# Self-loops of the adjacency strips: added by the Vector engine in SBUF instead of by a TensorE matmul, with the strip store moved one group later

A Trainium2 kernel in raw Bass, reviewed for correctness before it was run.

## The reference

~~~python
import numpy as np
import jax
import jax.numpy as jnp
def _softmax(x, axis=-1):
    return jax.nn.softmax(x, axis=axis)
def _gelu(x):
    return jax.nn.gelu(x, approximate=True)
def _silu(x):
    return jax.nn.silu(x)
def _sigmoid(x):
    return jax.nn.sigmoid(x)
def _layernorm(x, axis=-1, eps=1e-05):
    m = jnp.mean(x, axis=axis, keepdims=True)
    v = jnp.var(x, axis=axis, keepdims=True)
    return (x - m) / jnp.sqrt(v + eps)
def _scatter_add(tgt, idx, src, axis=0):
    return tgt.at[idx].add(src)
def _segment_sum(src, seg, n):
    return jax.ops.segment_sum(src, seg, n)
kernel_name = 'mk_gnn_preln_d2_gnn_r16_4d0414'
def setup_inputs(seed: int=0):
    np.random.seed(seed)
    _w = jnp.asarray
    def _rec_inputs():
        import jax
        import jax.numpy as jnp
        _gk = jax.random.key(seed)
        x = -0.000202 + 1 * jax.random.normal(jax.random.fold_in(_gk, 1), (6250, 128), jnp.float32)
        src = jax.random.randint(jax.random.fold_in(_gk, 2), (200000,), 0, 6250, jnp.int32)
        dst = jax.random.randint(jax.random.fold_in(_gk, 3), (200000,), 0, 6250, jnp.int32)
        _o = jnp.argsort(dst, stable=True)
        src = src[_o]
        dst = dst[_o]
        return (x, src, dst)
    x, src, dst = _rec_inputs()
    def _L0_gnn_setup():
        import jax, jax.numpy as jnp
        import numpy as np
        N, E = (3125, 50000)
        IN_F, OUT_F, H = (128, 128, 10)
        DH = 13
        def _layer_norm(x, w, b):
            mu = jnp.mean(x, axis=-1, keepdims=True)
            var = jnp.var(x, axis=-1, keepdims=True)
            return (x - mu) * jax.lax.rsqrt(var + 1e-05) * w + b
        key = jax.random.key(seed)
        ks = jax.random.split(key, 12)
        s = 0.05
        return {'h': jax.random.normal(ks[0], (N, IN_F), jnp.float32), 'src': jax.random.randint(ks[1], (E,), 0, N, jnp.int32), 'dst': jax.random.randint(ks[2], (E,), 0, N, jnp.int32), 'ln1_w': jnp.ones((IN_F,), jnp.float32), 'ln1_b': jnp.zeros((IN_F,), jnp.float32), 'W_att': jax.random.normal(ks[3], (IN_F, H * DH), jnp.float32) * s, 'hr_w': jax.random.normal(ks[4], (H * DH, OUT_F), jnp.float32) * s, 'hr_b': jnp.zeros((OUT_F,), jnp.float32), 'in_w': jnp.ones((OUT_F,), jnp.float32), 'in_b': jnp.zeros((OUT_F,), jnp.float32), 'w1': jax.random.normal(ks[5], (OUT_F, 4 * OUT_F), jnp.float32) * s, 'b1': jnp.zeros((4 * OUT_F,), jnp.float32), 'w2': jax.random.normal(ks[6], (4 * OUT_F, OUT_F), jnp.float32) * s, 'b2': jnp.zeros((OUT_F,), jnp.float32)}
    _L0_gnn_all = _L0_gnn_setup()
    _L0_gnn_in = {k: v for k, v in _L0_gnn_all.items() if k in ('ln1_w', 'ln1_b', 'W_att', 'hr_w', 'hr_b', 'in_w', 'in_b', 'w1', 'b1', 'w2', 'b2')}
    del _L0_gnn_all
    def _L1_gnn_setup():
        import jax, jax.numpy as jnp
        import numpy as np
        N_NODES = 6250
        N_EDGES = 37500
        D = 128
        EPS = 1e-05
        def _gcn_conv(x, src, dst, W, b, n_nodes):
            h = x @ W
            loops = jnp.arange(n_nodes, dtype=src.dtype)
            s = jnp.concatenate([src, loops])
            d = jnp.concatenate([dst, loops])
            deg = jax.ops.segment_sum(jnp.ones_like(d, dtype=h.dtype), d, num_segments=n_nodes)
            dis = jnp.where(deg > 0, jax.lax.rsqrt(deg), 0.0)
            norm = dis[s] * dis[d]
            msg = h[s] * norm[:, None]
            out = jax.ops.segment_sum(msg, d, num_segments=n_nodes)
            return out + b
        def _batch_norm(x, gamma, beta):
            mean = jnp.mean(x, axis=0)
            var = jnp.mean(jnp.square(x - mean), axis=0)
            return (x - mean) * jax.lax.rsqrt(var + EPS) * gamma + beta
        key = jax.random.key(seed)
        ks = jax.random.split(key, 16)
        glorot = lambda k, i, o: jax.random.normal(k, (i, o), jnp.float32) * np.sqrt(2.0 / (i + o))
        return {'x': jax.random.normal(ks[0], (N_NODES, D), jnp.float32), 'edge_src': jax.random.randint(ks[1], (N_EDGES,), 0, N_NODES, jnp.int32), 'edge_dst': jax.random.randint(ks[2], (N_EDGES,), 0, N_NODES, jnp.int32), 'W1': glorot(ks[3], D, D), 'b1': jnp.zeros((D,), jnp.float32), 'g1': jnp.ones((D,), jnp.float32), 'be1': jnp.zeros((D,), jnp.float32), 'W2': glorot(ks[4], D, D), 'b2': jnp.zeros((D,), jnp.float32), 'g2': jnp.ones((D,), jnp.float32), 'be2': jnp.zeros((D,), jnp.float32), 'W3': glorot(ks[5], D, D), 'b3': jnp.zeros((D,), jnp.float32)}
    _L1_gnn_all = _L1_gnn_setup()
    _L1_gnn_in = {k: v for k, v in _L1_gnn_all.items() if k in ('W1', 'b1', 'g1', 'be1', 'W2', 'b2', 'g2', 'be2', 'W3', 'b3')}
    del _L1_gnn_all
    return {'x': x, 'src': src, 'dst': dst, 'L0_gnn_ln1_w': _L0_gnn_in['ln1_w'], 'L0_gnn_ln1_b': _L0_gnn_in['ln1_b'], 'L0_gnn_W_att': _L0_gnn_in['W_att'], 'L0_gnn_hr_w': _L0_gnn_in['hr_w'], 'L0_gnn_hr_b': _L0_gnn_in['hr_b'], 'L0_gnn_in_w': _L0_gnn_in['in_w'], 'L0_gnn_in_b': _L0_gnn_in['in_b'], 'L0_gnn_w1': _L0_gnn_in['w1'], 'L0_gnn_b1': _L0_gnn_in['b1'], 'L0_gnn_w2': _L0_gnn_in['w2'], 'L0_gnn_b2': _L0_gnn_in['b2'], 'L1_gnn_W1': _L1_gnn_in['W1'], 'L1_gnn_b1': _L1_gnn_in['b1'], 'L1_gnn_g1': _L1_gnn_in['g1'], 'L1_gnn_be1': _L1_gnn_in['be1'], 'L1_gnn_W2': _L1_gnn_in['W2'], 'L1_gnn_b2': _L1_gnn_in['b2'], 'L1_gnn_g2': _L1_gnn_in['g2'], 'L1_gnn_be2': _L1_gnn_in['be2'], 'L1_gnn_W3': _L1_gnn_in['W3'], 'L1_gnn_b3': _L1_gnn_in['b3']}
def reference(x, src, dst, L0_gnn_ln1_w, L0_gnn_ln1_b, L0_gnn_W_att, L0_gnn_hr_w, L0_gnn_hr_b, L0_gnn_in_w, L0_gnn_in_b, L0_gnn_w1, L0_gnn_b1, L0_gnn_w2, L0_gnn_b2, L1_gnn_W1, L1_gnn_b1, L1_gnn_g1, L1_gnn_be1, L1_gnn_W2, L1_gnn_b2, L1_gnn_g2, L1_gnn_be2, L1_gnn_W3, L1_gnn_b3):
    import jax
    import jax.numpy as jnp
    def _L0_gnn_ref(h, src, dst, ln1_w, ln1_b, W_att, hr_w, hr_b, in_w, in_b, w1, b1, w2, b2):
        import jax, jax.numpy as jnp
        import numpy as np
        N, E = (3125, 50000)
        IN_F, OUT_F, H = (128, 128, 10)
        DH = 13
        def _layer_norm(x, w, b):
            mu = jnp.mean(x, axis=-1, keepdims=True)
            var = jnp.var(x, axis=-1, keepdims=True)
            return (x - mu) * jax.lax.rsqrt(var + 1e-05) * w + b
        n = h.shape[0]
        hn = _layer_norm(h, ln1_w, ln1_b)
        h_skip = hn
        ft = (hn @ W_att).reshape(n, H, DH)
        ft_s = ft[src]
        ft_d = ft[dst]
        scores = jnp.einsum('ehd,ehd->eh', ft_s, ft_d) / jnp.sqrt(jnp.float32(DH))
        m = jax.ops.segment_max(scores, dst, num_segments=n)
        ex = jnp.exp(scores - m[dst])
        z = jax.ops.segment_sum(ex, dst, num_segments=n)
        a = ex / z[dst]
        agg = jax.ops.segment_sum(ft_s * a[:, :, None], dst, num_segments=n)
        out = jax.nn.elu(agg)
        out = out.reshape(n, H * DH) @ hr_w + hr_b
        out = out + h_skip
        out = _layer_norm(out, in_w, in_b)
        skip2 = out
        out = jax.nn.elu(out @ w1 + b1)
        out = jax.nn.elu(out @ w2 + b2)
        return out + skip2
    def _L1_gnn_ref(x, edge_src, edge_dst, W1, b1, g1, be1, W2, b2, g2, be2, W3, b3):
        import jax, jax.numpy as jnp
        import numpy as np
        N_NODES = 6250
        N_EDGES = 37500
        D = 128
        EPS = 1e-05
        def _gcn_conv(x, src, dst, W, b, n_nodes):
            h = x @ W
            loops = jnp.arange(n_nodes, dtype=src.dtype)
            s = jnp.concatenate([src, loops])
            d = jnp.concatenate([dst, loops])
            deg = jax.ops.segment_sum(jnp.ones_like(d, dtype=h.dtype), d, num_segments=n_nodes)
            dis = jnp.where(deg > 0, jax.lax.rsqrt(deg), 0.0)
            norm = dis[s] * dis[d]
            msg = h[s] * norm[:, None]
            out = jax.ops.segment_sum(msg, d, num_segments=n_nodes)
            return out + b
        def _batch_norm(x, gamma, beta):
            mean = jnp.mean(x, axis=0)
            var = jnp.mean(jnp.square(x - mean), axis=0)
            return (x - mean) * jax.lax.rsqrt(var + EPS) * gamma + beta
        n = x.shape[0]
        h = _gcn_conv(x, edge_src, edge_dst, W1, b1, n)
        h = jax.nn.relu(_batch_norm(h, g1, be1))
        h = _gcn_conv(h, edge_src, edge_dst, W2, b2, n)
        h = jax.nn.relu(_batch_norm(h, g2, be2))
        h = jax.nn.relu(_gcn_conv(h, edge_src, edge_dst, W3, b3, n))
        h = _gcn_conv(h, edge_src, edge_dst, W3, b3, n)
        return h
    h = jnp.maximum(_layernorm(x, axis=-1), 0.0)
    x = x + _L0_gnn_ref(h, src, dst, L0_gnn_ln1_w, L0_gnn_ln1_b, L0_gnn_W_att, L0_gnn_hr_w, L0_gnn_hr_b, L0_gnn_in_w, L0_gnn_in_b, L0_gnn_w1, L0_gnn_b1, L0_gnn_w2, L0_gnn_b2)
    h = jnp.maximum(_layernorm(x, axis=-1), 0.0)
    x = x + _L1_gnn_ref(h, src, dst, L1_gnn_W1, L1_gnn_b1, L1_gnn_g1, L1_gnn_be1, L1_gnn_W2, L1_gnn_b2, L1_gnn_g2, L1_gnn_be2, L1_gnn_W3, L1_gnn_b3)
    return x
_drawn_inputs = setup_inputs
def setup_inputs(seed=0):
    import zlib
    import numpy as np
    out = dict(_drawn_inputs(seed))
    spreads = {'L0_gnn_ln1_w': (1.0, 0.2),
     'L0_gnn_ln1_b': (0.0, 0.1),
     'L0_gnn_hr_b': (0.0, 0.1),
     'L0_gnn_in_w': (1.0, 0.2),
     'L0_gnn_in_b': (0.0, 0.1),
     'L0_gnn_b1': (0.0, 0.1),
     'L0_gnn_b2': (0.0, 0.1),
     'L1_gnn_b1': (0.0, 0.8),
     'L1_gnn_g1': (1.0, 0.6),
     'L1_gnn_be1': (0.0, 0.8),
     'L1_gnn_b2': (0.0, 0.8),
     'L1_gnn_g2': (1.0, 0.575),
     'L1_gnn_be2': (0.0, 0.648),
     'L1_gnn_b3': (0.0, 0.1)}
    factors = {'L1_gnn_W1': 8.0, 'L1_gnn_W2': 7.198}
    for name, (base, spread) in spreads.items():
        noise = np.random.default_rng([zlib.crc32(name.encode()), seed]).standard_normal(out[name].shape)
        drawn = base * np.exp(spread * noise) if base else spread * noise
        out[name] = jnp.asarray(drawn.astype(out[name].dtype))
    for name, factor in factors.items():
        out[name] = (out[name] * factor).astype(out[name].dtype)
    return out
~~~

## The kernel before

This version passed the check below.

Parts that the change does not touch are left out, as marked.

~~~python
import concourse.bass as bass
from concourse import mybir
from concourse.alu_op_type import AluOpType as ALU
from contextlib import ExitStack
F32 = mybir.dt.float32
BF16 = mybir.dt.bfloat16
FP16 = mybir.dt.float16
I32 = mybir.dt.int32
ACT = mybir.ActivationFunctionType
AX = mybir.AxisListType
ds = bass.ds
P = 128
D = 128
N = 6250
E = 200000
NT = -(-N // P)
NP = NT * P
N_LAST = N - (NT - 1) * P
H, DH = 10, 13
HD = H * DH
BATCH = 7
NB = NT // BATCH
BW = BATCH * D
GC = 8
GE = GC * P
NG = -(-E // GE)
EP = NG * GE
EJ = EP // P
SUB = 32
NS = NP // SUB
HALF = 4
NA = SUB // HALF
NH = NP // HALF
SC = 2
SW = SC * P
STRIP = NT * SUB
KEYS = NT * HALF
KSTEP = 256
TC = 35
TW = TC * P
COARSE = 56
FRONT = 16
EX = -(-(E + TW) // (16 * P)) * 16 * P
EXJ = EX // P
NOWHERE = NP
TAB = NP + P
NEG = -1.0e38
EPS = 1e-5
FORCE_GENERAL = 0.5
UN = 4
GRP = 512
NGR = NP // GRP
SPG = GRP // SUB
TILES = ((0, 2), (2, 5), (7, 7), (14, 7), (21, 7), (28, 7), (35, 7), (42, 7))
NW = len(TILES)
CHUNKS = [(0, 16), (16, 16), (32, 17)]
CMAX = 17
GH = NG // 2
WD = 64
MID = WD // 2
WA = HD + H + 1
BACK = 8
FAINT = 1.0e-26
BELOW = 4
BLOCKS = -(-NH // P)
CQ = ((0, 393), (393, 392), (785, 392), (1177, 392))
def gnn_program(nc, t):
    out = t["out"]
    dram = lambda name, shape, dt: nc.dram_tensor(name, shape, dt).ap()
# ... lines 70 to 82 left out
    with top:
        def sb(name, shape, dt, on=top):
            return on.enter_context(nc.sbuf_tensor(name, shape, dt))
        def pb(name, shape, dt, on):
            return on.enter_context(nc.psum_tensor(name, shape, dt))
        held = []
        def sem(name):
            held.append(nc.alloc_semaphore(name))
# ... lines 91 to 136 left out
        g["cv_bet"] = sb("cv_bet", [D, 2], F32)
        g["cv_cnt0"] = sb("cv_cnt0", [P, SPG, CMAX * SUB], BF16)
        g["dis_row"] = sb("dis_row", [P, NP], F32)
        with ExitStack() as mid:
# ... lines 141 to 157 left out
def prelude(nc, t, sb, pb, sem, g, ln_batch):
    dst_pad, src_pad, edge_key, ft_tab, row_tab, agg_tab, hnT_dram = (g[k] for k in (
        "dst_pad", "src_pad", "edge_key", "ft_tab", "row_tab", "agg_tab", "hnT_dram"))
    x_sb, ident, ident_bf, ones, eps, irr_part, src_all, sched, shared, spots, key_cols, low_cols = (
        g[k] for k in ("x_sb", "ident", "ident_bf", "ones", "eps", "irr_part", "src_all", "sched", "shared", "spots",
                       "key_cols", "low_cols"))
    J = EJ // COARSE
    FULL = E // EJ
    REST = E - FULL * EJ
    GREST = E - (NG - 1) * GE
    MANY = FULL // 16 * 16
    GMANY = GH // 16 * 16
    EK = EX - EP
    PAD_KEY = float((NOWHERE >> 2) * (KSTEP - HALF) + NOWHERE)
    with ExitStack() as c:
# ... lines 173 to 178 left out
        src_s = sb("src_s", [P, EJ], I32, c)
        nxt = sb("nxt", [P, 1], I32, c)
        strip_of = sb("strip_of", [P, EJ], I32, c)
        falls = strip_of[:].bitcast(F32)
# ... lines 183 to 235 left out
        CYCLES = range(-2, NB + 1)
        there = lambda i: 0 <= i < NB
        pair = lambda i: [b for b in (2 * i - 2, 2 * i - 1) if 0 <= b < BLOCKS]
        in_block = lambda b: min(P, NH - b * P)
        tiles = lambda i: slice(i * BATCH, (i + 1) * BATCH)
        wide = [P, BATCH, D]
        def wait(engine, semaphore, value):
# ... lines 243 to 258 left out
        def _(pool):
            link = Chain(pool, s["pool_chain"])
            nc.gpsimd.memset(fill_no[:], NOWHERE)
            nc.gpsimd.memset(fill_zero[:], 0)
            nc.gpsimd.iota(thr[:], [[HALF, NH + 1]], base=0, channel_multiplier=0,
                           allow_small_or_imprecise_dtypes=True).then_inc(s["pool_const"], 1)
            nc.gpsimd.memset(fill_neg[:], -1)
# ... lines 266 to 273 left out
            nc.gpsimd.iota(strip_no[:], [[KSTEP, P]], base=0, channel_multiplier=0, allow_small_or_imprecise_dtypes=True)
            nc.gpsimd.tensor_copy(ident_bf[:], ident[:]).then_inc(s["pool_const"], 1)
            pool.wait_ge(s["by_src_in"], 96)
            nc.gpsimd.tensor_copy(src_f[:], by_src[:]).then_inc(s["src_f"], 1)
# ... lines 278 to 296 left out
        def _(sp):
            sp.wait_ge(s["pool_const"], 1)
            load_edges(sp, dst_s, t["dst"], fill_no, s["dst_in"])
            sp.dma_start(w_att[:], t["L0_gnn_W_att"]).then_inc(s["w_in"], 16)
            with nc.allow_non_contiguous_dma(reason="vectors, one value per partition"):
                sp.dma_start(lnw[:], t["L0_gnn_ln1_w"].rearrange("(d a) -> d a", a=1)).then_inc(s["w_in"], 16)
                sp.dma_start(lnb[:], t["L0_gnn_ln1_b"].rearrange("(d a) -> d a", a=1)).then_inc(s["w_in"], 16)
# ... lines 304 to 349 left out
        def _(dve):
# ... lines 351 to 381 left out
            def key_columns(b):
                m = in_block(b)
                to = key_cols[:, b * P // NA:(b * P + m) // NA].rearrange("p g a c -> p c (g a)")
                turned_keys = block_ps[b % 2][:, 0:SC * m].rearrange("p (c n) -> p c n", c=SC)
                dve.wait_ge(s["keys_turned"], b + 1)
                nc.vector.scalar_tensor_tensor(to, turned_keys, -float(KSTEP * P * b),
                                               strip_no[:, 0:m].unsqueeze(1).to_broadcast([P, SC, m]), ALU.add, ALU.subtract
                                               ).then_inc(s["key_cols_made"], 1)
            def counts():
# ... lines 391 to 404 left out
            def edge_keys():
# ... lines 406 to 408 left out
                link(nc.vector.tensor_scalar(src_s[:], src_s[:], P - 1, None, ALU.bitwise_and))
                link(nc.vector.scalar_tensor_tensor(kf, strip_of[:], float(KSTEP - HALF), dst_s[:], ALU.mult, ALU.add))
                nc.vector.tensor_copy(keys[:, :, 1], src_s[:])
                nc.vector.scalar_tensor_tensor(keys[:, :, 0], hi, float(HALF), kf, ALU.mult, ALU.add
                                               ).then_inc(s["keys_made"], 1)
                dve.wait_ge(s["keys_made"], 1)
# ... lines 415 to 467 left out
            def find_falls():
                nc.vector.tensor_tensor(falls[:, 0:EJ - 1], dst_s[:, 0:EJ - 1], dst_s[:, 1:EJ], ALU.is_gt)
                link(nc.vector.tensor_tensor(falls[:, EJ - 1:EJ], dst_s[:, EJ - 1:EJ], nxt[:], ALU.is_gt))
                nc.vector.tensor_reduce(falls_n[:], falls, AX.X, ALU.add).then_inc(s["falls_made"], 1)
            def oddities():
# ... lines 473 to 518 left out
        def _(act):
# ... lines 520 to 522 left out
            load_groups(act, by_dst, t["dst"], fill_no, s["by_dst_in"])
            with nc.allow_non_contiguous_dma(reason="first and last destination of every group, and of every row"):
                of_group = t["dst"][0:(NG - 1) * GE].rearrange("(g e) -> e g", e=GE)
                act.dma_start(lasts[0:1, 0:NG - 1], of_group[GE - 1:GE, :]).then_inc(s["ends_in"], 16)
                act.dma_start(bases[0:1, 0:NG - 1], of_group[0:1, :]).then_inc(s["ends_in"], 16)
                act.dma_start(nxt[0:FULL - 1, :], t["dst"][EJ:FULL * EJ].rearrange("(p j) -> p j", j=EJ)[:, 0:1]
                              ).then_inc(s["ends_in"], 16)
            act.dma_start(lasts[0:1, NG - 1:NG], t["dst"][E - 1:E].rearrange("(a b) -> a b", a=1)).then_inc(s["ends_in"], 16)
            act.dma_start(bases[0:1, NG - 1:NG], t["dst"][(NG - 1) * GE:(NG - 1) * GE + 1].rearrange("(a b) -> a b", a=1)
                          ).then_inc(s["ends_in"], 16)
            act.dma_start(nxt[FULL - 1:FULL, :], t["dst"][FULL * EJ:FULL * EJ + 1].rearrange("(a b) -> a b", a=1)
                          ).then_inc(s["ends_in"], 16)
            act.dma_start(nxt[FULL:FULL + 1, :], fill_no[0:1, 0:1]).then_inc(s["ends_in"], 16)
            act.wait_ge(s["filled"], 1)
            def root(i, ln, var, used, done):
# ... lines 538 to 568 left out
            def low_columns(b):
                m = in_block(b)
                to = low_cols[:, b * P // NA:(b * P + m) // NA].rearrange("p g a c -> p c (g a)")
                act.wait_ge(s["key_cols_made"], b + 1)
                nc.scalar.copy(to, block_ps[b % 2][:, SC * m:2 * SC * m].rearrange("p (c n) -> p c n", c=SC)
                               ).then_inc(s["low_cols_made"], 1)
            for i in CYCLES:
# ... lines 576 to 592 left out
        def _(pe):
# ... lines 594 to 637 left out
            def turn_keys(b):
# ... lines 639 to 641 left out
                for f in range(2):
                    for k in range(SC):
                        at = (f * SC + k) * m
                        last = nc.tensor.transpose(block_ps[b % 2][:, at:at + m],
                                                   key_rows[0:m, b % BELOW, k * P:(k + 1) * P, f], ident[0:m, 0:m])
# ... lines 647 to 665 left out
def attention(nc, t, sb, pb, sem, g):
    ft_tab, row_tab, agg_tab, adj, sched, src_all, shared, ident, ident_bf, spots, key_cols, low_cols = (g[k] for k in (
        "ft_tab", "row_tab", "agg_tab", "adj", "sched", "src_all", "shared", "ident", "ident_bf", "spots", "key_cols",
        "low_cols"))
    hr_w, hr_3, in_w, in_b, w1, b1, w2, b2 = (g[k] for k in ("hr_w", "hr_3", "in_w", "in_b", "w1", "b1", "w2", "b2"))
    R3 = HD + 1 - P
    WEIGHTS_AT = 2 * UN
    LD = 6
    FU = 6
    OU = 5
    SU = 3
    LAG = 3
    QS = 2
    QC = QS * SC
    HC = GC // 2
    RS = float(DH) ** -0.5
    EX_AT = 256
    with ExitStack() as c:
        win = sb("win", [P, UN, HD], F32, c)
        rows = sb("rows", [5, UN, 512], FP16, c)
        low = sb("low", [P, 2, NA * SC - LD], F32, c)
        fts = [sb(f"fts{u}", [P, GC, HD], F32, c) for u in range(FU)]
        ohdT = sb("ohdT", [P, UN, 512], F32, c)
        oh = sb("oh", [P, OU, HC, 2, WD], F32, c)
        prod = sb("prod", [P, GC, HD], F32, c)
        score = sb("score", [P, SU, GC * H + 1], F32, c)
        most = sb("most", [1, 2], F32, c)
        signs = sb("signs", [1, 2], F32, c)
        shift = sb("shift", [P, 2, 2], F32, c)
        fade = sb("fade", [WD, 2, 2], F32, c)
        move = sb("move", [WD, 2, 2], F32, c)
        terms = sb("terms", [P, 2, GC, WA], F32, c)
        res = sb("res", [WD, UN, WA], F32, c)
        iota_sb = sb("iota_sb", [P, KEYS + P], F32, c)
        own = sb("own", [SUB, NA, 2 * KEYS], BF16, c)
        own_low = sb("own_low", [SUB, 2 * P - SUB], BF16, c)
        lo_iota = sb("lo_iota", [P, P], FP16, c)
        ohk = sb("ohk", [P, 2, NA * SC, KEYS], BF16, c)
        ohl = sb("ohl", [P, 2, NA * SC, P], BF16, c)
        dist_l = sb("dist_l", [P, NA * SC - LD, P], BF16, c)
        strip = sb("strip", [P, 2, NT, NA, HALF], BF16, c)
        iota_ps = pb("iota_ps", [P, 512], F32, c)
        adj_ps = [pb(f"adj_ps{q}", [P, 512], F32, c) for q in range(2)]
        ftd_ps = pb("ftd_ps", [P, 2, 512], F32, c)
        near_ps = pb("near_ps", [P, 512], F32, c)
        agg_ps = pb("agg_ps", [P, 512], F32, c)
        most_ps = pb("most_ps", [P, 512], F32, c)
        iotas = sem("iotas")
        consts = sem("consts")
        rest_zero, weights_in = sem("rest_zero"), sem("weights_in")
        own_made = sem("own_made")
        win_in = [sem(f"win_in{u}") for u in range(UN)]
        rows_in = [sem(f"rows_in{h}") for h in range(2)]
        gathered = [sem(f"gathered{u}") for u in range(FU)]
        strip_out = [sem(f"strip_out{u}") for u in range(2)]
        (agg_out, keys_done, dist_l_done, ohl_done, adj_done, strip_done, near_done, ohdT_done, close_done,
         oh_done, ftd_done, prod_done, score_done, top_done, turned, most_done, spread, shift_done, exp_done,
         fade_done, moves_done, lows_done, kept_done, terms_done, agg_done, res_done) = (
            sem("at_" + s) for s in (
                "agg_out", "keys_done", "dist_l_done", "ohl_done", "adj_done", "strip_done", "near_done",
                "ohdT_done", "close_done", "oh_done", "ftd_done", "prod_done", "score_done", "top_done",
                "turned", "most_done", "spread", "shift_done", "exp_done", "fade_done", "moves_done", "lows_done", "kept_done", "terms_done",
                "agg_done", "res_done"))
        block = c.enter_context(nc.Block())
        class Group:
            def __init__(self, n):
                self.n, self.j, self.u, self.s = n, n // UN, n % UN, n % 2
                self.f, self.o, self.c = n % FU, n % OU, n % SU
            def at(self, d):
                return Group(self.n + d)
            def exists(self):
                return 0 <= self.n < NG
            def after(self, d):
# ... lines 739 to 745 left out
        def _(sp):
# ... lines 747 to 752 left out
            def node_weights():
                for to, at in ((hr_w[:], t["L0_gnn_hr_w"][0:P, :]), (w1[:], t["L0_gnn_w1"]),
                               (in_w[:], row_bc(t["L0_gnn_in_w"])), (in_b[:], row_bc(t["L0_gnn_in_b"])),
                               (w2[:], t["L0_gnn_w2"].rearrange("(f p) d -> p f d", p=P))):
                    sp.dma_start(to, at).then_inc(weights_in, 16)
                with nc.allow_non_contiguous_dma(reason="a bias, one value per partition"):
                    sp.dma_start(b1[:], t["L0_gnn_b1"].rearrange("(f p) -> p f", p=P)).then_inc(weights_in, 16)
                    sp.dma_start(b2[:], t["L0_gnn_b2"].rearrange("(p a) -> p a", a=1)).then_inc(weights_in, 16)
# ... lines 761 to 788 left out
            for u in range(2):
                sp.wait_ge(strip_out[u], 16 * (NG // 2))
        @block.gpsimd
        def _(pool):
            nc.gpsimd.iota(iota_sb[:, 0:KEYS], [[1, KEYS]], base=0, channel_multiplier=0,
                           allow_small_or_imprecise_dtypes=True)
            nc.gpsimd.iota(iota_sb[:, KEYS:KEYS + P], [[1, P]], base=0, channel_multiplier=0,
                           allow_small_or_imprecise_dtypes=True)
            nc.gpsimd.iota(lo_iota[:], [[1, P]], base=0, channel_multiplier=0, allow_small_or_imprecise_dtypes=True
                           ).then_inc(iotas, 1)
            for n in range(NG):
                u = n % FU
                if n >= FU:
                    pool.wait_ge(terms_done, n - FU + 1)
                for k in range(GC):
                    if k == HC and n >= LAG + 1:
                        pool.wait_ge(shift_done, n - LAG)
                    nc.gpsimd.indirect_dma_start(fts[u][:, k, :], None, ft_tab[:, :],
                                                 bass.IndirectOffsetOnAxis(src_all[:, n, k:k + 1], 0)
                                                 ).then_inc(gathered[u], 16)
        @block.vector
        def _(dve):
            nc.vector.memset(score[:, 0, GC * H:GC * H + 1], NEG).then_inc(consts, 1)
            nc.vector.memset(signs[:, 0:1], -RS).then_inc(consts, 1)
            nc.vector.memset(signs[:, 1:2], RS).then_inc(consts, 1)
            nc.vector.memset(rows[:], 1.0).then_inc(consts, 1)
            nc.vector.memset(fade[:], 1.0).then_inc(consts, 1)
            nc.vector.memset(own[:], 0.0).then_inc(own_made, 1)
            nc.vector.memset(own_low[:], 0.0).then_inc(own_made, 1)
            nc.vector.memset(hr_3[:], 0.0).then_inc(rest_zero, 1)
            dve.wait_ge(own_made, 2)
            nc.vector.tensor_copy(own[:, :, KEYS:KEYS + HALF], ident_bf[0:SUB, 0:SUB].rearrange("p (a d) -> p a d", d=HALF)
                                  ).then_inc(own_made, 1)
            nc.vector.tensor_copy(own_low[:, P - SUB:P], ident_bf[0:SUB, 0:SUB]).then_inc(own_made, 1)
            for s in range(2):
                nc.vector.memset(terms[:, s, :, WA - 1:WA], 1.0).then_inc(consts, 1)
            dve.wait_ge(iotas, 1)
            nc.vector.tensor_copy(iota_ps[:, 0:KEYS + P], iota_sb[:]).then_inc(consts, 1)
            dve.wait_ge(consts, 8)
            key_no, lo_no = iota_ps[:, 0:KEYS], iota_ps[:, KEYS:KEYS + P]
            def columns(table, k):
                return table[:, k.n].rearrange("p a c -> p (a c)")
            def low_one_hots(k):
                if k.after(2):
                    dve.wait_ge(adj_done, 4 * (k.n - 1))
                nc.vector.tensor_tensor(ohl[:, k.s, 0:LD, :], lo_no.unsqueeze(1).to_broadcast([P, LD, P]),
                                        columns(low_cols, k)[:, 0:LD].unsqueeze(2).to_broadcast([P, LD, P]), ALU.is_equal)
            def key_one_hots(k, q):
                at = slice(q * QC, (q + 1) * QC)
                nc.vector.tensor_tensor(ohk[:, k.s, at, :], key_no.unsqueeze(1).to_broadcast([P, QC, KEYS]),
                                        columns(key_cols, k)[:, at].unsqueeze(2).to_broadcast([P, QC, KEYS]), ALU.is_equal
                                        ).then_inc(keys_done, 1)
            def highest(k):
# ... lines 842 to 866 left out
                    terms[:, k.s, :, 0:HD].rearrange("p c (h d) -> p c h d", d=DH),
                    fts[k.f][:].rearrange("p c (h d) -> p c h d", d=DH),
                    most_ps[:, EX_AT:EX_AT + GC * H].rearrange("p (c h) -> p c h", h=H).unsqueeze(3)
                    .to_broadcast([P, GC, H, DH]), ALU.mult
                ).then_inc(terms_done, 1)
            def last_products(k):
                dve.wait_ge(ftd_done, 4 * k.n + 4)
                products(k, HC - 1, 1)
                dve.wait_ge(prod_done, 2 * k.n + 2)
                if k.after(SU):
                    dve.wait_ge(kept_done, k.n - SU + 1)
                nc.vector.tensor_reduce(score[:, k.c, 0:GC * H], prod[:].rearrange("p c (h d) -> p (c h) d", d=DH),
                                        AX.X, ALU.add).then_inc(score_done, 1)
                dve.wait_ge(score_done, k.n + 1)
                if k.after(SU):
                    dve.wait_ge(turned, k.n - SU + 1)
                nc.vector.tensor_reduce(score[:, k.at(1).c, GC * H:GC * H + 1],
                                        score[:, k.c, :], AX.X, ALU.max).then_inc(top_done, 1)
            def body(k):
                one, two, late = k.at(-1), k.at(-2), k.at(-LAG)
                if k.exists():
                    low_one_hots(k)
                    key_one_hots(k, 0)
                    key_one_hots(k, 1)
                    key_one_hots(k, 2)
                if one.exists():
                    first_products(one)
                if two.exists():
                    highest(two)
                if k.exists():
                    key_one_hots(k, 3)
                if late.exists():
                    weighted(late)
                    if late.after(1):
                        fade_boundary(late)
                if one.exists():
                    last_products(one)
            steps(body, LAG)
        @block.scalar
        def _(act):
            act.wait_ge(iotas, 1)
            def low_distances(k):
                own = low_cols[:, k.n].rearrange("p a c -> p (a c)")
                if k.after(2):
                    act.wait_ge(dist_l_done, k.n - 1)
                nc.scalar.copy(low[:, k.s, :], own[:, LD:NA * SC]).then_inc(lows_done, 1)
                if k.after(1):
                    act.wait_ge(ohl_done, k.n)
                act.wait_ge(lows_done, k.n + 1)
                for n in range(NA * SC - LD):
                    last = nc.scalar.activation(dist_l[:, n, :], lo_iota[:], ACT.Abs, bias=low[:, k.s, n:n + 1], scale=-1.0)
                last.then_inc(dist_l_done, 1)
            def low_one_hots(k):
                if k.after(2):
                    act.wait_ge(adj_done, 4 * (k.n - 1))
                act.wait_ge(dist_l_done, k.n + 1)
                nc.scalar.activation(ohl[:, k.s, LD:NA * SC, :], dist_l[:], ACT.Relu, bias=1.0, scale=-1.0
                                     ).then_inc(ohl_done, 1)
            def destination_rows(k):
# ... lines 926 to 944 left out
                    nc.scalar.activation(fade[:, k.s, 0:1], shift[0:WD, k.s, 0:1], ACT.Exp,
                                         bias=shift[0:WD, 1 - k.s, 1:2]).then_inc(fade_done, 1)
                if k.after(2):
                    act.wait_ge(agg_done, k.n - 1)
                nc.scalar.activation(terms[:, k.s, :, HD:HD + H],
                                     score[:, k.c, 0:GC * H].rearrange("p (c h) -> p c h", h=H), ACT.Exp,
                                     bias=shift[:, k.s, 0:1], scale=RS).then_inc(kept_done, 1)
            def result(k):
                act.wait_ge(agg_done, k.n + 1)
                if k.after(UN):
                    act.wait_ge(agg_out, 16 * (k.n - UN + 1))
                nc.scalar.copy(res[:, k.u, :], agg_ps[0:WD, 0:WA]).then_inc(res_done, 1)
            def copy_quarter(k, q):
                act.wait_ge(adj_done, 4 * k.n + q + 1)
                nc.scalar.copy(strip[:, k.s, :, QS * q:QS * (q + 1), :].rearrange("p t a d -> p a t d"),
                               adj_ps[q % 2][:, 0:QS * KEYS].rearrange("p (a t d) -> p a t d", a=QS, d=HALF)
                               ).then_inc(strip_done, 1)
            def body(k):
                nxt, late, over = k.at(1), k.at(-LAG), k.at(-LAG - 1)
                if k.exists():
                    if k.after(2):
                        act.wait_ge(strip_out[k.s], 16 * (k.j * (UN // 2) + k.u // 2))
                    copy_quarter(k, 0)
                if late.exists():
                    numerators(late)
                if nxt.exists():
                    destination_rows(nxt)
                if k.exists():
                    copy_quarter(k, 1)
                if over.exists():
                    result(over)
                if nxt.exists():
                    destination_columns(nxt)
                if k.exists():
                    copy_quarter(k, 2)
                if nxt.exists():
                    low_distances(nxt)
                    low_one_hots(nxt)
                if k.exists():
                    copy_quarter(k, 3)
                    act.wait_ge(strip_done, 4 * k.n + 4)
                    act.dma_start(adj[k.n],
                                  strip[:, k.s].rearrange("p t a d -> p (t a d)")).then_inc(strip_out[k.s], 16)
            zero = Group(0)
            low_distances(zero)
            low_one_hots(zero)
            destination_rows(zero)
            destination_columns(zero)
            steps(body, LAG + 1)
        @block.tensor
        def _(pe):
            def count(k, q):
                pe.wait_ge(keys_done, 4 * k.n + q + 1)
                if q * QC <= LD < (q + 1) * QC:
                    pe.wait_ge(ohl_done, k.n + 1)
                if q >= 2 or k.after(1):
                    pe.wait_ge(strip_done, 4 * k.n + q - 1)
                tile_of = own[:, q * QS:(q + 1) * QS, KEYS - HALF * k.j:2 * KEYS - HALF * k.j]
                nc.tensor.matmul(adj_ps[q % 2][:, 0:QS * KEYS], own_low[:, P - SUB - SUB * k.u:2 * P - SUB - SUB * k.u], tile_of, start=True, stop=False)
                for a in range(QS):
                    for m in range(SC):
                        n = q * QC + a * SC + m
                        last = nc.tensor.matmul(adj_ps[q % 2][:, a * KEYS:(a + 1) * KEYS], ohl[:, k.s, n, :],
                                                ohk[:, k.s, n, :], start=False, stop=(a == QS - 1 and m == SC - 1))
                last.then_inc(adj_done, 1)
            def nearness(k):
                pe.wait_ge(rows_in[k.u // 2], 16 * (k.j + 1))
                if k.after(1):
                    pe.wait_ge(oh_done, k.n)
                nc.tensor.matmul(near_ps[:], spots[:], rows[:, k.u, :], start=True, stop=True).then_inc(near_done, 1)
            def closeness(k):
                pe.wait_ge(ohdT_done, k.n + 1)
                for m in range(HC):
                    last = nc.tensor.matmul(near_ps[:, m * P:(m + 1) * P], rows[:, k.u, m * P:(m + 1) * P], spots[:],
                                            start=True, stop=True)
                last.then_inc(close_done, 1)
            def destination_features(k, c0, n):
                for m in range(n):
                    for half in range(2):
                        at = slice(half * WD, (half + 1) * WD)
                        last = nc.tensor.matmul(ftd_ps[:, half, m * HD:(m + 1) * HD],
                                                ohdT[at, k.u, (c0 + m) * P:(c0 + m + 1) * P], win[at, k.u, :],
# ... lines 1027 to 1050 left out
            def add_terms(k, columns):
                for n in columns:
                    half, col = divmod(n, HC)
                    nc.tensor.matmul(agg_ps[0:WD, 0:WA], oh[:, k.o, col, half, :], terms[:, k.s, n, :],
                                     start=(n == 0), stop=False)
            def first_sums(k):
                pe.wait_ge(terms_done, k.n + 1)
# ... lines 1058 to 1064 left out
            def carried(k):
                before = k.at(-1)
                pe.wait_ge(moves_done, k.n)
                nc.tensor.matmul(agg_ps[0:1, 0:WA - 1], move[:, k.s, 0:1], res[:, before.u, 0:WA - 1],
                                 start=False, stop=False)
                nc.tensor.matmul(agg_ps[0:1, WA - 1:WA], move[:, k.s, 1:2], res[:, before.u, WA - 1:WA],
                                 start=False, stop=False)
            def last_sum(k):
                nc.tensor.matmul(agg_ps[0:WD, 0:WA], oh[:, k.o, HC - 1, 1, :], terms[:, k.s, GC - 1, :],
                                 start=False, stop=True).then_inc(agg_done, 1)
            def body(k):
                nxt, one, two, late = k.at(1), k.at(-1), k.at(-2), k.at(-LAG)
                if late.exists():
                    broadcast_highest(late)
                if two.exists():
                    turn_highest(two)
                if k.exists():
                    count(k, 0)
                if nxt.exists():
                    nearness(nxt)
                if k.exists():
                    count(k, 1)
                    count(k, 2)
                if one.exists():
                    last_features(one)
                if nxt.exists():
                    closeness(nxt)
                if k.exists():
                    count(k, 3)
                if late.exists():
                    first_sums(late)
                    later_sums(late)
                if k.exists():
                    first_features(k)
                if late.exists():
                    if late.after(1):
                        carried(late)
                    last_sum(late)
            zero = Group(0)
            pe.wait_ge(own_made, 4)
            nearness(zero)
            closeness(zero)
            steps(body, LAG)
def normalise(nc, t, sb, pb, sem, g):
    agg_tab, raw, dis_col, ones, irr_part, irregular = (g[k] for k in (
        "agg_tab", "raw", "dis_col", "ones", "irr_part", "irregular"))
    with ExitStack() as c:
        z = sb("no_z", [P, BATCH, H], F32, c)
        root = sb("no_root", [P, NT], F32, c)
        odd = sb("no_odd", [P, NT, H + 1], F32, c)
        odd_n = sb("no_odd_n", [P, 1], F32, c)
        odd_ps = pb("no_odd_ps", [P, 512], F32, c)
        raw_in = [sem(f"no_raw_in{k}") for k in range(NB)]
        chain, marked, rooted, odd_made, odd_sum = (sem("no_" + s) for s in (
            "chain", "marked", "rooted", "odd_made", "odd_sum"))
        block = c.enter_context(nc.Block())
        load = lambda engine, k: engine.dma_start(
            raw[:, k * BATCH:(k + 1) * BATCH, :],
# ... lines 1123 to 1128 left out
        def _(dve):
            link = Chain(dve, chain)
            for k in range(NB):
                b = slice(k * BATCH, (k + 1) * BATCH)
                dve.wait_ge(raw_in[k], 16)
                nc.vector.scalar_tensor_tensor(odd[:, b, 0:H], raw[:, b, HD:HD + H], FAINT,
# ... lines 1135 to 1161 left out
def general_attention(nc, t, sb, pb, sem, g):
    src_pad, dst_pad, ft_tab, edge_score, max_tab, acc, dis_col, ident, irregular = (g[k] for k in (
        "src_pad", "dst_pad", "ft_tab", "edge_score", "max_tab", "raw", "dis_col", "ident", "irregular"))
    W = HD + H + 1
    NCH = EP // P
    with ExitStack() as c:
# ... lines 1168 to 1243 left out
        def _(dve):
            flag = dve.value_load(irregular[0:1, 0:1], min_val=0, max_val=1)
            with dve.If(flag):
# ... lines 1247 to 1253 left out
                PER = 3
# ... lines 1255 to 1330 left out
def node_update(nc, t, sb, pb, sem, g, ln_batch):
    raw, hnT_dram, x_sb, ident, eps, hT = (g[k] for k in ("raw", "hnT_dram", "x_sb", "ident", "eps", "hT"))
    hr_w, hr_3, in_w, in_b, w1, b1, w2, b2 = (g[k] for k in ("hr_w", "hr_3", "in_w", "in_b", "w1", "b1", "w2", "b2"))
    dis_col, dis_row, dis_tab = (g[k] for k in ("dis_col", "dis_row", "dis_tab"))
    cv_W, cv_bias, cv_gam, cv_bet, cv_cnt0, adj = (g[k] for k in ("cv_W", "cv_bias", "cv_gam", "cv_bet", "cv_cnt0", "adj"))
    F = 4 * D
    BH = BW // 2
    R3 = HD + 1 - P
    RA = BATCH * R3
    with ExitStack() as c:
# ... lines 1341 to 1378 left out
        def _(sp):
            for i in range(2):
                sp.dma_start(hnT[i][:].rearrange("f b p -> f (b p)"), hnT_dram[:, i * BW:(i + 1) * BW]).then_inc(hn_in[i], 16)
            with nc.allow_non_contiguous_dma(reason="one value per node, once"):
                sp.dma_start(dis_tab.rearrange("(t p) -> p t", p=P), dis_col[:]).then_inc(dis_out, 16)
            sp.wait_ge(dis_out, 16)
# ... lines 1385 to 1389 left out
            for l, name in enumerate(("W1", "W2", "W3", "W3")):
                sp.dma_start(cv_W[:, l, :], t["L1_gnn_" + name]).then_inc(cv_in, 16)
            with nc.allow_non_contiguous_dma(reason="vectors, one value per partition"):
                col = lambda n: t["L1_gnn_" + n].rearrange("(d a) -> d a", a=1)
                for l, name in enumerate(("b1", "b2", "b3", "b3")):
# ... lines 1395 to 1398 left out
            b0, m = CHUNKS[0]
            sp.dma_start(cv_cnt0[:, :, 0:m * SUB], adj[0:SPG, :, b0 * SUB:(b0 + m) * SUB].rearrange("t p s -> p t s")
                         ).then_inc(cv_in, 16)
            sp.wait_ge(dis_in, 16)
# ... lines 1403 to 1560 left out
        def _(pe):
# ... lines 1562 to 1578 left out
            def project(i, tiles):
                pe.wait_ge(s["elT"], i + 1)
                pe.wait_ge(hn_in[i % 2], 16 * (i // 2 + 1))
                for b in tiles:
                    at = block_of(el_ps, b)
                    nc.tensor.matmul(at, hnT[i % 2][:, b, :], ident[:], start=True, stop=False)
                    nc.tensor.matmul(at, elT[:, b, :], hr_w[:], start=False, stop=False)
                    last = nc.tensor.matmul(at, el3T[:], hr_3[:, b, :], start=False, stop=True)
                if b == BATCH - 1:
                    last.then_inc(s["projected"], 1)
# ... lines 1589 to 1632 left out
def convolutions(nc, t, sb, pb, sem, g):
    (adj, x_sb, ident, ident_bf, dis_col, dis_row, eps, hT, out, src_pad, dst_pad, parts_tab, irregular) = (g[k] for k in (
        "adj", "x_sb", "ident", "ident_bf", "dis_col", "dis_row", "eps", "hT", "out", "src_pad", "dst_pad", "parts_tab",
        "irregular"))
    NCH = EP // P
    L = 4
    LATE = 3
    with ExitStack() as c:
        parts = sb("cv_parts", [P, 3, NT, D], BF16, c)
        cnt = [g["cv_cnt0"]] + [sb(f"cv_cnt{q}", [P, SPG, CMAX * SUB], BF16, c) for q in (1, 2)]
        W, bias, gam, bet = (g[k] for k in ("cv_W", "cv_bias", "cv_gam", "cv_bet"))
        stage = [sb(f"cv_stage{u}", [D, BATCH, P], F32, c) for u in range(2)]
# ... lines 1645 to 1674 left out
        NGA = NGR + 1
        LW = NP - NGR * GRP
# ... lines 1677 to 1758 left out
        def _(dve):
# ... lines 1760 to 1769 left out
            PER = 3
            for l in range(L):
# ... lines 1772 to 1838 left out
                with dve.Else():
# ... lines 1840 to 1847 left out
                    if l < L - 1:
# ... lines 1849 to 1853 left out
                        finish_group(l * NGA + NGR, 0, l * uses[0] + NGR // 2, slice(NGR * GRP, NP), LW,
                                     slice(NGR * GRP, N), stats[:, NGR:NGR + 1, :]).then_inc(s["y"], 1)
                    else:
                        for i in range(NGR):
# ... lines 1858 to 2025 left out
_INS = ['x', 'src', 'dst', 'L0_gnn_ln1_w', 'L0_gnn_ln1_b', 'L0_gnn_W_att', 'L0_gnn_hr_w', 'L0_gnn_hr_b',
        'L0_gnn_in_w', 'L0_gnn_in_b', 'L0_gnn_w1', 'L0_gnn_b1', 'L0_gnn_w2', 'L0_gnn_b2', 'L1_gnn_W1', 'L1_gnn_b1',
        'L1_gnn_g1', 'L1_gnn_be1', 'L1_gnn_W2', 'L1_gnn_b2', 'L1_gnn_g2', 'L1_gnn_be2', 'L1_gnn_W3', 'L1_gnn_b3']
def kernel(**inputs):
# ... lines 2030 to 2035 left out
    for name in _INS:
        a = _np.ascontiguousarray(inputs[name])
        arrays[f"in_{name}"] = a
        aps[name] = nc.dram_tensor(f"in_{name}", a.shape, _mybir.dt.from_np(a.dtype), kind="ExternalInput").ap()
    aps["out"] = nc.dram_tensor("out_0", (6250, 128), _mybir.dt.float32, kind="ExternalOutput").ap()
# ... lines 2041 to 2044 left out
~~~

## The change

Each group counts a 32-destination strip of the adjacency matrix by one-hot matmuls, and the diagonal (self-loop) entries used to come from an extra matmul per quarter against two shifted identity tables. The new version drops those tables and matmuls. Once ScalarE has copied all four quarters of a strip to SBUF, VectorE adds a 32×32 block of the identity in place. The strip is then stored from the next group's trip, so TensorE does four fewer matmuls per group.

~~~diff
--- before.py
+++ after.py
@@ -696,10 +696,8 @@
         move = sb("move", [WD, 2, 2], F32, c)
         terms = sb("terms", [P, 2, GC, WA], F32, c)
         res = sb("res", [WD, UN, WA], F32, c)
         iota_sb = sb("iota_sb", [P, KEYS + P], F32, c)
-        own = sb("own", [SUB, NA, 2 * KEYS], BF16, c)
-        own_low = sb("own_low", [SUB, 2 * P - SUB], BF16, c)
         lo_iota = sb("lo_iota", [P, P], FP16, c)
         ohk = sb("ohk", [P, 2, NA * SC, KEYS], BF16, c)
         ohl = sb("ohl", [P, 2, NA * SC, P], BF16, c)
         dist_l = sb("dist_l", [P, NA * SC - LD, P], BF16, c)
@@ -712,9 +710,9 @@
         most_ps = pb("most_ps", [P, 512], F32, c)
         iotas = sem("iotas")
         consts = sem("consts")
         rest_zero, weights_in = sem("rest_zero"), sem("weights_in")
-        own_made = sem("own_made")
+        loops_done = sem("loops_done")
         win_in = [sem(f"win_in{u}") for u in range(UN)]
         rows_in = [sem(f"rows_in{h}") for h in range(2)]
         gathered = [sem(f"gathered{u}") for u in range(FU)]
         strip_out = [sem(f"strip_out{u}") for u in range(2)]
@@ -812,15 +810,9 @@
             nc.vector.memset(signs[:, 0:1], -RS).then_inc(consts, 1)
             nc.vector.memset(signs[:, 1:2], RS).then_inc(consts, 1)
             nc.vector.memset(rows[:], 1.0).then_inc(consts, 1)
             nc.vector.memset(fade[:], 1.0).then_inc(consts, 1)
-            nc.vector.memset(own[:], 0.0).then_inc(own_made, 1)
-            nc.vector.memset(own_low[:], 0.0).then_inc(own_made, 1)
             nc.vector.memset(hr_3[:], 0.0).then_inc(rest_zero, 1)
-            dve.wait_ge(own_made, 2)
-            nc.vector.tensor_copy(own[:, :, KEYS:KEYS + HALF], ident_bf[0:SUB, 0:SUB].rearrange("p (a d) -> p a d", d=HALF)
-                                  ).then_inc(own_made, 1)
-            nc.vector.tensor_copy(own_low[:, P - SUB:P], ident_bf[0:SUB, 0:SUB]).then_inc(own_made, 1)
             for s in range(2):
                 nc.vector.memset(terms[:, s, :, WA - 1:WA], 1.0).then_inc(consts, 1)
             dve.wait_ge(iotas, 1)
             nc.vector.tensor_copy(iota_ps[:, 0:KEYS + P], iota_sb[:]).then_inc(consts, 1)
@@ -881,14 +873,22 @@
                 if k.after(SU):
                     dve.wait_ge(turned, k.n - SU + 1)
                 nc.vector.tensor_reduce(score[:, k.at(1).c, GC * H:GC * H + 1],
                                         score[:, k.c, :], AX.X, ALU.max).then_inc(top_done, 1)
+            def self_loops(k):
+                at = slice(SUB * k.u, SUB * (k.u + 1))
+                dve.wait_ge(strip_done, 4 * k.n + 4)
+                tile = strip[at, k.s, k.j].rearrange("p a d -> p (a d)")
+                nc.vector.tensor_tensor(tile, tile, ident_bf[at, at], ALU.add).then_inc(loops_done, 1)
             def body(k):
                 one, two, late = k.at(-1), k.at(-2), k.at(-LAG)
                 if k.exists():
                     low_one_hots(k)
                     key_one_hots(k, 0)
                     key_one_hots(k, 1)
+                if one.exists():
+                    self_loops(one)
+                if k.exists():
                     key_one_hots(k, 2)
                 if one.exists():
                     first_products(one)
                 if two.exists():
@@ -959,9 +959,9 @@
                 nc.scalar.copy(strip[:, k.s, :, QS * q:QS * (q + 1), :].rearrange("p t a d -> p a t d"),
                                adj_ps[q % 2][:, 0:QS * KEYS].rearrange("p (a t d) -> p a t d", a=QS, d=HALF)
                                ).then_inc(strip_done, 1)
             def body(k):
-                nxt, late, over = k.at(1), k.at(-LAG), k.at(-LAG - 1)
+                nxt, one, late, over = k.at(1), k.at(-1), k.at(-LAG), k.at(-LAG - 1)
                 if k.exists():
                     if k.after(2):
                         act.wait_ge(strip_out[k.s], 16 * (k.j * (UN // 2) + k.u // 2))
                     copy_quarter(k, 0)
@@ -972,8 +972,12 @@
                 if k.exists():
                     copy_quarter(k, 1)
                 if over.exists():
                     result(over)
+                if one.exists():
+                    act.wait_ge(loops_done, one.n + 1)
+                    act.dma_start(adj[one.n],
+                                  strip[:, one.s].rearrange("p t a d -> p (t a d)")).then_inc(strip_out[one.s], 16)
                 if nxt.exists():
                     destination_columns(nxt)
                 if k.exists():
                     copy_quarter(k, 2)
@@ -981,11 +985,8 @@
                     low_distances(nxt)
                     low_one_hots(nxt)
                 if k.exists():
                     copy_quarter(k, 3)
-                    act.wait_ge(strip_done, 4 * k.n + 4)
-                    act.dma_start(adj[k.n],
-                                  strip[:, k.s].rearrange("p t a d -> p (t a d)")).then_inc(strip_out[k.s], 16)
             zero = Group(0)
             low_distances(zero)
             low_one_hots(zero)
             destination_rows(zero)
@@ -998,15 +999,13 @@
                 if q * QC <= LD < (q + 1) * QC:
                     pe.wait_ge(ohl_done, k.n + 1)
                 if q >= 2 or k.after(1):
                     pe.wait_ge(strip_done, 4 * k.n + q - 1)
-                tile_of = own[:, q * QS:(q + 1) * QS, KEYS - HALF * k.j:2 * KEYS - HALF * k.j]
-                nc.tensor.matmul(adj_ps[q % 2][:, 0:QS * KEYS], own_low[:, P - SUB - SUB * k.u:2 * P - SUB - SUB * k.u], tile_of, start=True, stop=False)
                 for a in range(QS):
                     for m in range(SC):
                         n = q * QC + a * SC + m
                         last = nc.tensor.matmul(adj_ps[q % 2][:, a * KEYS:(a + 1) * KEYS], ohl[:, k.s, n, :],
-                                                ohk[:, k.s, n, :], start=False, stop=(a == QS - 1 and m == SC - 1))
+                                                ohk[:, k.s, n, :], start=(m == 0), stop=(m == SC - 1))
                 last.then_inc(adj_done, 1)
             def nearness(k):
                 pe.wait_ge(rows_in[k.u // 2], 16 * (k.j + 1))
                 if k.after(1):
@@ -1100,9 +1099,8 @@
                     if late.after(1):
                         carried(late)
                     last_sum(late)
             zero = Group(0)
-            pe.wait_ge(own_made, 4)
             nearness(zero)
             closeness(zero)
             steps(body, LAG)
 def normalise(nc, t, sb, pb, sem, g):
~~~

## The check

The check is the build for the chip, then a run in the instruction-level simulator with its race detector on. The run must end, and the outputs must be finite and agree with the reference within bounds. The ways it can end:

A. it passes
B. a data race: two accesses to the same memory (SBUF, PSUM or DRAM) that nothing orders, a PSUM bank conflict among them
C. a semaphore race: a wait that different increments can meet, or an increment or clear that is not ordered with a wait and can change what the wait sees
D. deadlock or hang: instructions wait on each other for ever, whether the build finds the cycle, the simulator stops, or the run times out
E. NaN or inf turns up in an output or on the way
F. wrong values: finite, but they differ from the reference by more than the check allows
G. a read of memory that was never written or still holds another tile's data, or an access out of bounds
H. the build refuses the kernel: no space, an operand or instruction that the hardware rules do not allow, or a check of the builder such as low-precision accumulation
I. the chip stops the program with an error

## The review, before the run

**Placement of the diagonal.** The old pair put a one at partition `SUB*u + i`, key column `HALF*j + d` of block `a`, where `a*4 + d == i`. After `copy_quarter` that is `strip[SUB*u+i, s, j, a, d]`. The new `tile = strip[at, k.s, k.j]`, flattened as `(a d)`, plus `ident_bf[at, at]`, hits the same elements. All 196 strips get it, as before. Both SBUF inputs and the output start at partition `32*u`, so the Vector engine skill page's same-quadrant advice for two SBUF inputs holds.

**PSUM accumulation.** `adj_ps[q % 2]` is one bank, with columns 0:196 for a=0 and 196:392 for a=1. The new flags are `start=(m == 0), stop=(m == SC - 1)`. The a=1 start clears the written-bits of the whole bank, but a=0 already has both its matmuls. As the Trainium skill's PSUM page states, a start clears bits and leaves data. `closeness` already uses several starts in one bank. Bank reuse is still ordered by `pe.wait_ge(strip_done, 4 * k.n + q - 1)`.

**Strip buffer.** The chain for group n is:
- ACT copies four quarters, each incrementing `strip_done`.
- DVE waits `strip_done, 4 * k.n + 4`, adds, and increments `loops_done`.
- ACT waits `loops_done, one.n + 1` and issues the DMA. The removed ACT wait on `strip_done` is implied through DVE.
- Group n+2 reuses the slot after `strip_out[k.s] >= 16 * (j*2 + u//2)`, which is 16·((n+2)//2). That counts group n's store, issued in trip n+1 before trip n+2 begins.

Only one store per `strip_out` semaphore is in flight. Group 195's store is issued in trip 196, which `steps(body, LAG + 1)` should reach, and DVE's `steps(body, LAG)` should reach it too. Each semaphore ends at 16·98, matching SP's final wait.

**Deadlock.** This is the doubtful place, since DVE now waits on ACT in the middle of a trip.
- DVE trip k waits for ACT's `copy_quarter(k-1, 3)`. That needs PE `count(k-1, 3)`, whose keys DVE issued in trip k-1.
- ACT trip k-1 itself waits for `loops_done` of k-2, which DVE signals in trip k-1.
- ACT trip k reaches its `loops_done` wait after `copy_quarter(k,1)` and `destination_rows(k+1)`. These need keys (k,0) and (k,1), which DVE issues before `self_loops`. Keys (k,2), issued afterwards, are first needed by `count(k,2)`, ahead of PE's `closeness(k+1)` and ACT's `destination_columns(k+1)`. Both lie beyond the ACT wait.
- `numerators(late)`, which raises `fade_done`, stays ahead of the wait, so `fade_boundary` is not held up by it.

The waits visible in the code form no cycle.

**Same-engine hazards that the old ACT wait might have covered.** `low_distances` still waits `lows_done, k.n + 1` late in each trip that has a next group, which covers the earlier ACT work. `dist_l_done` and `ohl_done` are waited on explicitly. In the tail, the old code also ran trips 196 to 198 without the strip wait, and it passed.

**Removed start-up wait.** `pe.wait_ge(own_made, 4)` also placed PE after the `rows` memset. `nearness` still waits `rows_in`. The DMA into `rows` overlaps that memset, so SP must already order the two; those lines are not shown. `signs` and `score` are reached through later DVE increments. The `consts` count is still 8.

**Numerics and space.** Counts are small integers, and count plus one is exact in bf16 up to 256. The add is elementwise, not a reduction. SBUF use falls and the semaphore count is unchanged.

**Least trust:** the mid-trip DVE wait on `strip_done`, because some `numerators`, `highest` and `destination_*` lines are hidden.

Chances: A 0.90, B 0.03, C 0.01, D 0.03, E 0.003, F 0.012, G 0.005, H 0.008, I 0.002.

Forecast: A

## The result

The version passed the check. It also gave the right result on a Trainium2 chip.

## Why

**The sum lands on the same element.** Group n = 4j + u. The old pair of matmuls put a one at partition `32u + i` and key column `4j + d` of block a, with i = 4a + d. After `copy_quarter` that element is `strip[32u + i, s, j, a, d]`. The new `tile = strip[at, k.s, k.j]` flattens (a, d) to i, and `ident_bf[at, at]` holds its ones at row i, column i. A block from another tile index would have moved the diagonal to another source tile, giving finite but wrong values (not run).

**The counts still start from nothing.** Without the identity matmul, no single write covers all 392 columns of `adj_ps[q % 2]`. The two accumulations now start separately, with `start=(m == 0), stop=(m == SC - 1)`. As the Trainium skill's page "PSUM — Partial Sum Buffer" states, a start clears the written-bits of the whole bank in the quadrants written and leaves the data. The loop over a is the outer one, so block a=0 has both its matmuls before block a=1 starts. With m outside, the start of a=1 would clear the bits of a=0, and the second matmul of a=0 would overwrite the first (not run).

**Strip slot: ScalarE, VectorE, DMA, ScalarE again.**
- VectorE waits `dve.wait_ge(strip_done, 4 * k.n + 4)`, which four increments per group can meet only after all of that group's quarters.
- The store waits `act.wait_ge(loops_done, one.n + 1)`, so it follows the sum and, through it, the copies.
- Group n+2 takes the slot back after `act.wait_ge(strip_out[k.s], 16 * (k.j * (UN // 2) + k.u // 2))`, which is 16·(k//2) for group k and so counts group k-2's store. That store is issued in trip k-1, ahead of the wait in ScalarE's code.

With 196 groups, each `strip_out` ends at 16·98, which SP's last wait asks for. Issuing the store two trips late would put it behind the slot wait in the same trip: ScalarE would wait at the top of trip k for a store further down that trip (not run).

**The new wait in the middle of VectorE's trip.** In code order VectorE issues keys (k,0) and (k,1), then waits in `self_loops(one)`, then issues keys (k,2). The wait needs quarter 3 of group k-1, whose keys were issued in trip k-1. ScalarE reaches its `loops_done` wait in trip k after quarters 0 and 1 of group k, for which the keys are already out. ScalarE's wait in trip k is for the sum behind VectorE's wait of trip k, and VectorE's wait is for a copy that ScalarE issues in trip k-1, ahead of its own wait of trip k. So in the code printed these waits run back trip by trip and close no cycle. With `self_loops(k)` in that place, VectorE would wait for quarter 3 of group k while standing ahead of `key_one_hots(k, 2)`, and `count(k, 2)` waits for those keys: a deadlock (not run).

**Partitions.** The two inputs and the output all start at partition 32u. Reading `ident_bf[0:SUB, 0:SUB]` gives the same numbers, but for u > 0 the inputs start in different quadrants. The Trainium skill's page "VectorE: DVE Perf Modes" names that as a pair that can hang with a later Vector instruction and that the compiler back end refuses for `tensor_tensor` (not run).

**Not settled.** The passing run covers the dropped `own_made` wait and the order of the loads into `rows`, but the code printed does not show what orders the latter. The counts are not open in this way: an element sums `SC` = 2 matmuls over 128 rows of one-hots, so the count before the self-loop is at most 256, and bf16 holds the integers up to 256 exactly. Only a sum of 257 would not be exact, and the old copy from PSUM wrote bf16 too. Whether the change is faster is not shown.

## On a chip

The version also gave the right result on a chip, so for these inputs little is left open; nothing shown says whether the simulator models the VectorE hang between two SBUF inputs in different quadrants, which rests on the Trainium skill's page "VectorE: DVE Perf Modes". The code avoids that case by slicing both inputs with `at`. How much timing slack the later store has on the chip rests on nothing shown.

## The review in hindsight

The forecast was right. The step that decided it was the placing of waits in code order: "These need keys (k,0) and (k,1), which DVE issues before `self_loops`." Together with the count of stores per slot, it closed the two likeliest failures, a cycle between VectorE and ScalarE and a strip slot overwritten in flight. The PSUM step also held, because it checked that block a=0 had both its matmuls before the second start.

One range is incomplete, though true as far as it goes. The review says the old tail ran "trips 196 to 198" without the strip wait. On ScalarE, `over` is `k.at(-LAG - 1)`, so the result of group 195 falls in trip 199 and the tail reaches that trip. The argument does not change.

## What to carry to other kernels

When work moves from a matmul into an in-place sum on another engine, list each wait of the new chain in code order on every engine it passes through, follow it back to the instruction it needs and to the waits that stand ahead of that instruction, and check that the path does not return to the same wait. When a store moves to a later trip, check that it still stands ahead of the wait that takes its slot back, and recount the increments up to the last trip. When a matmul that opened a whole bank goes away, check that the first matmul on every column read is a start or finds the written-bits there cleared by an earlier start, and that no start falls inside another open accumulation of that bank in the quadrants it writes. For a VectorE operation with two SBUF inputs, slice both inputs so that they start at the same partition.
